# A change to a kernel

A Trainium2 kernel in raw Bass. Each change is traced through the code before it is run; then its result is given, and at the end why.

## The inputs

The reference program's inputs, by name, type and shape:

~~~text
x: float32 [8, 256, 256]
ctx_2048: float32 [8, 77, 512]
mask_BxS2_ik0: int32 [8, 77]
mask_BxS2_if0: int32 [8, 77]
L0_xattn_b: float32 [1]
L0_ffn_gate_w: float32 [256, 8]
L0_ffn_Wg: float32 [8, 256, 704]
L0_ffn_Wu: float32 [8, 256, 704]
L0_ffn_Wd: float32 [8, 704, 256]
L0_ffn_Sg: float32 [256, 352]
L0_ffn_Su: float32 [256, 352]
L0_ffn_Sd: float32 [352, 256]
L1_xattn_W_in: float32 [256, 256]
L1_xattn_b_in: float32 [256]
L1_xattn_g_res: float32 [256]
L1_xattn_g_init: float32 [512]
L1_ffn_gate_w: float32 [32, 256]
L1_ffn_e_bias: float32 [32]
L1_ffn_up_w: float32 [32, 128, 256]
L1_ffn_down_w: float32 [32, 256, 128]
L1_ffn_shared_up_w: float32 [512, 256]
L1_ffn_shared_down_w: float32 [256, 512]
~~~

## The kernel

This version passes the check below. Parts that the changes do not touch are left out, as marked.

~~~python
from contextlib import ExitStack
import numpy as np
import concourse.bass as bass
from concourse import mybir
F32 = mybir.dt.float32
BF16 = mybir.dt.bfloat16
I32 = mybir.dt.int32
U32 = mybir.dt.uint32
ALU = mybir.AluOpType
ACT = mybir.ActivationFunctionType
AX = mybir.AxisListType
P = 128
B, S, D = 8, 256, 256
NT = B * S // P
NG = NT // 4
GB = (0, 4, 8, 12, NT)
NR = len(GB) - 1
# ... lines 18 to 26 left out
TOPK = 6
RW = 300
RW0, TRASH0 = D + 4, NBLK * P + P
RK, RC, RT6 = D, D + 8, D + 40
NB1 = (B * S * TOPK + E1 * (P - 1)) // P
# ... lines 32 to 52 left out
def shape_constants():
    c = np.zeros((P, NC_ + RW + 4 * P), np.float32)
    c[:, NC_ + RW:] = (GB[3] * P + np.arange(4 * P)) * TOPK + TRASH
# ... lines 56 to 76 left out
    c[:, CT6:CT6 + NT] = (np.arange(NT)[None, :] * P + np.arange(P)[:, None]) * TOPK + TRASH
# ... lines 78 to 107 left out
class Lane:
    def __init__(self, e, signals):
        self.e, self.s, self.dry = e, signals, isinstance(e, Dry)
        self.count, self.met, self.order, self.copy, self.last = {}, {}, {}, None, None
# ... lines 112 to 123 left out
    def land(self, name, *key):
        return self.up(name, key, 16)
    def wait_ge(self, name, *key):
        if any(isinstance(k, int) and k < 0 for k in key):
            return
        value = self.s.at.get((self.copy, name, key), self.s.at.get((None, name, key)))
        if value is None:
            if not self.dry:
                raise KeyError((self.copy, name, key))
            return
        home = SHARED.get(name, name)
        if self.met.get(home, 0) < value:
            self.met[home] = value
            self.e.wait_ge(self.s.sem(home), value)
    def copies(self, number, limits, body):
        count, met, order, ends = dict(self.count), dict(self.met), dict(self.order), []
# ... lines 140 to 153 left out
        self.met = {k: min(m.get(k, 0) for _, m in ends) for k in ends[0][1]}
# ... lines 155 to 176 left out
OWN = (TOPK * GB[3] + E1) // 2
UNITS = [(c, g) for g in range(NR) for c in range(SC)]
GROUP = {i: g for g in range(NR) for i in range(GB[g], GB[g + 1])}
# ... lines 180 to 198 left out
READY = tuple(8 * g + 15 for g in range(NR - 1))
# ... lines 200 to 204 left out
for g_ in range(NR - 1):
# ... lines 206 to 246 left out
def build(nc, x, ctxt, vb, mask, plT, b0, gate0, w0, w0s, winT, b_in, g_res, g_init, gate1, e_bias, w1, consts, out):
# ... lines 248 to 252 left out
    DY1 = nc.dram_tensor("rows_out", (TRASH + B * S * TOPK, D), F32).ap()
    yd = DY[TRASH0:TRASH0 + B * S * 2, :].rearrange("(t p k) d -> t p k d", p=P, k=2)
    y6d = DY1[TRASH:TRASH + B * S * TOPK, :].rearrange("(t p k) d -> t p (k d)", p=P, k=TOPK)
    cxd = ctxt.rearrange("b k d -> k b d")
    with ExitStack() as st:
# ... lines 258 to 291 left out
        MEM = sb("MEM", [P, 38624])
# ... lines 293 to 296 left out
        ROOM = MEM[:, 23808:36904]
        CX = ROOM[0:KV, 0:4096].rearrange("k (b d) -> k b d", b=B)
        A = ROOM[:, 4096:8320]
        XNA = ROOM[:, 8320:12480].rearrange("p (t d) -> p t d", t=NT)
# ... lines 301 to 359 left out
        XR = MEM[:, 27904:27904 + NT * RW].rearrange("p (t c) -> p t c", t=NT)
# ... lines 361 to 408 left out
        def pe_program(q):
# ... lines 410 to 478 left out
            def router_turn(i, n):
# ... lines 480 to 483 left out
                for c in range(2):
                    t = e.transpose(PB[:, k, 256 + c * P:256 + (c + 1) * P], XNA[:, i, c * P:(c + 1) * P], ident)
# ... lines 486 to 517 left out
            def turn_x(n, nb):
                kind, i = item(n, nb)
                src = XS[:, i % 3, :] if kind == "b" else XNA[:, i, :] if i < EARLY else XLATE[:, i % 2, :]
# ... lines 521 to 583 left out
            def mid(g, name, b6, b7):
                a = GB[g]
# ... lines 586 to 612 left out
                if name == "t2":
                    q.wait_ge("q2", g)
                    for h, b in ((0, b6), (1, b7)):
                        idle(b)
                        for i in (a + 2 * h, a + 2 * h + 1):
                            for c in range(2):
                                t = e.transpose(PB[:, b, (2 * (i % 2) + c) * P:(2 * (i % 2) + c + 1) * P],
                                                XR[:, i, c * P:(c + 1) * P], ident)
# ... lines 621 to 676 left out
            def up1(n):
                c, g = UNITS[n]
                lo, hi = GB[g] * P, GB[g + 1] * P
# ... lines 680 to 687 left out
            def down1(n):
                c, g = UNITS[n]
                a, m = GB[g], GB[g + 1] - GB[g]
# ... lines 691 to 722 left out
            def up2(s):
# ... lines 724 to 727 left out
                q.wait_ge("drn", NR - 1)
# ... lines 729 to 773 left out
        def act_program(q):
            e = q.e
            e.dma_start(CX[:, 0:2, :], cxd[:, 0:2, :]).then_inc(*q.land("in_ctx0"))
            e.dma_start(MI, mask.rearrange("b k -> (b k)").partition_broadcast(P)).then_inc(*q.land("in_mask"))
            e.dma_start(PLI, plT).then_inc(*q.land("in_pl"))
            e.dma_start(GI, g_init[0:D].partition_broadcast(KV)).then_inc(*q.land("in_gi"))
            e.dma_start(CX[:, 2:B, :], cxd[:, 2:B, :]).then_inc(*q.land("in_ctx1"))
# ... lines 781 to 810 left out
            def router_rows(i):
                q.wait_ge("norm2", i // 4)
                e.activation(XNA[:, i, 0:D], X[:, i, :], ACT.Identity, bias=BX[:, i:i + 1],
# ... lines 814 to 855 left out
            def mid(g, name, b6=2, b7=3):
                a = GB[g]
                if name in ("q1", "q2"):
                    to = XQ if name == "q1" else XR[:, a:a + 4, 0:D]
# ... lines 860 to 907 left out
            def up1(n):
                c, g = UNITS[n]
                w = (GB[g + 1] - GB[g]) * P
# ... lines 911 to 929 left out
            def step(s, n_pairs):
                if 0 <= s - 2 < n_pairs:
# ... lines 932 to 934 left out
                    q.wait_ge("gy", NR - 1)
                    for b in (2 * r, 2 * r + 1):
                        if r < OWN:
                            q.wait_ge(f"yb{b % 16}", b - 16)
# ... lines 939 to 957 left out
            def end1(c):
# ... lines 959 to 961 left out
                for h in range(2):
                    i = GB[3] + 2 * h
                    q.wait_ge("total", h)
                    e.dma_start(od[:, i:i + 2, :], X[:, i:i + 2, :]).then_inc(*q.land("out_b", i))
            q.copies(number1, [2 * n for n in PAIRS], end1)
        def dve_program(q):
# ... lines 968 to 1197 left out
            e.reciprocal(XNA[:, :, D + 2], PR[:, 0, :]).then_inc(*q.mark("l0_v"))
            q.wait_ge(*q.last)
            e.scalar_tensor_tensor(XNA[:, :, D + 3], PR[:, 1, :], -1.0, XNA[:, :, D + 2], ALU.add, ALU.mult).then_inc(
# ... lines 1201 to 1260 left out
            e.tensor_copy(XNA[:, :, D], SF[:, 0, :])
            e.tensor_copy(XNA[:, :, D + 1], CC[:, CT0:CT0 + NT])
# ... lines 1263 to 1347 left out
            def norm2(g, name, scale, shift, *off):
                a, b = GB[g], GB[g + 1]
# ... lines 1350 to 1353 left out
            def mid(g, name, b6=2, b7=3):
                a, b = GB[g], GB[g + 1]
# ... lines 1356 to 1399 left out
            def route_init():
# ... lines 1401 to 1420 left out
                e.memset(XR[:, :, RT6:RW], 0.0).then_inc(*q.mark("mid_v"))
                q.wait_ge(*q.last)
                e.tensor_copy(XR[:, :, RT6], CC[:, CT6:CT6 + NT]).then_inc(*q.mark("mid_v"))
# ... lines 1424 to 1426 left out
            def picks(g):
# ... lines 1428 to 1463 left out
                top(scb, rep, TOPK)
                q.wait_ge(*q.last)
                e.tensor_tensor(smb, s32, rep[:, :, 0:32], ALU.is_gt).then_inc(*q.mark("smb", g))
            def shares(g):
                a, b = GB[g], GB[g + 1]
# ... lines 1469 to 1478 left out
                e.scalar_tensor_tensor(XR[:, a:b, RC:RC + 32], cmb, 2.5, bc(den, 32), ALU.mult, ALU.mult)
            def slots(g, b7):
                a, b = GB[g], GB[g + 1]
# ... lines 1482 to 1517 left out
                for i in range(a, b):
                    t = e.max(XR[:, i, RK:RK + 8], tt[:, i - a, :])
                t.then_inc(*q.mark("mid_v"))
                q.wait_ge(*q.last)
                e.tensor_copy(SLOT1[:, a:b, :], XR[:, a:b, RK:RK + 8]).then_inc(*q.mark("slot1", g))
# ... lines 1523 to 1556 left out
            def behind_blocks(g, name, *banks):
                mid(g, name, *banks)
                if name == "left":
                    pages_left(g)
                    if g == NR - 1:
# ... lines 1562 to 1564 left out
            def number_pages():
                q.wait_ge("base", NR - 1)
# ... lines 1567 to 1579 left out
            def down1(n):
                c, g = UNITS[n]
                a, m = GB[g], GB[g + 1] - GB[g]
# ... lines 1583 to 1635 left out
            def sum_rows(i):
                y = Y6[place(i)]
                q.wait_ge(f"l6_{place(i)}", i)
                e.tensor_tensor(y[:, 0:3 * D], y[:, 0:3 * D], y[:, 3 * D:6 * D], ALU.add).then_inc(*q.mark("l1_v"))
                q.wait_ge(*q.last)
                e.tensor_tensor(y[:, 0:D], y[:, 0:D], y[:, D:2 * D], ALU.add).then_inc(*q.mark("l1_v"))
                t = q.last
                yield
                q.wait_ge(*t)
                e.tensor_tensor(y[:, 0:D], y[:, 0:D], y[:, 2 * D:3 * D], ALU.add).then_inc(*q.mark("l1_v"))
                q.wait_ge(*q.last)
                q.wait_ge("drn", GROUP[i])
                e.tensor_tensor(X[:, i, :], X[:, i, :], y[:, 0:D], ALU.add).then_inc(*q.mark("sv", i))
                yield
            running = [None]
            def step(s, n_pairs):
                if s < 0:
                    q.wait_ge("tabe")
                    for j in range(4):
                        q.wait_ge(f"w1{j}", 8 * j + 7)
                for k in range(0 if s < 0 else s + 3, min(s + 4, n_pairs)):
                    if k % 2 == 0:
                        packed[k // 2] = four_experts(q, k // 2)
                    weights2(k)
                if s + 1 < n_pairs and (s + 1) % 2 == 0:
                    meta1((s + 1) // 2)
                if 0 <= s < n_pairs:
                    ht = HT1[:, s % 3, :, :].rearrange("p b c -> p (b c)")
                    q.wait_ge("brl", s)
                    e.tensor_tensor(ht, ht, PB[:, up_bank(s), 0:256], ALU.mult).then_inc(*q.mark("bh", s))
                if OWN <= s - 1 < n_pairs:
                    one_hot(s - 1)
                if s in SUM6:
                    running[0] = sum_rows(SUM6[s])
                    next(running[0])
                if s - 2 in SUM6:
                    whole(running[0])
                if s in (53, 54):
                    whole(sum_rows(s - 47))
            for s in range(-1, COMMON):
                step(s, 58)
            def end1(c):
                n_pairs = PAIRS[c]
                for s in range(COMMON, n_pairs + 2):
                    step(s, n_pairs)
                for i in range(9, NT, 2):
                    whole(sum_rows(i))
                    if i > GB[3]:
                        h = (i - GB[3]) // 2
                        q.wait_ge("sv", i)
                        q.wait_ge("sp", i - 1)
                        q.wait_ge("owned", h)
                        e.tensor_tensor(X[:, i - 1:i + 1, :], X[:, i - 1:i + 1, :],
                                        PB[:, 6 + h, :].rearrange("p (t d) -> p t d", t=2), ALU.add).then_inc(
                            *q.mark("total", h))
            q.copies(number1, [2 * n for n in PAIRS], end1)
        def pool_program(q):
            e = q.e
            e.memset(ONB[:], 1.0).then_inc(*q.mark("set", "onb"))
            e.memset(WK[:, 2512:3744], 0.0).then_inc(*q.mark("set", "kb0"))
            e.memset(SSW[:, :, NH * KV:], 0.0).then_inc(*q.mark("set", "pad"))
            e.memset(ZERO, 0.0).then_inc(*q.mark("set", "zero"))
            e.memset(SELA, 1.0).then_inc(*q.mark("set", "sela"))
            q.wait_ge("in_cc")
            e.tensor_scalar(CT2B, CC[:, CT2:CT2 + 2 * S], 1.0, 0.0, ALU.mult, ALU.add).then_inc(*q.mark("set", "ct2"))
            for n in range(NT + 7):
                if 0 <= n - 1 < NT:
                    i = n - 1
                    s = SS[:, i % 2, :, :]
                    q.wait_ge("mx", i)
                    e.tensor_tensor(s, s, M8[:].unsqueeze(2).broadcast_to([P, NH, KV]), ALU.subtract).then_inc(
                        *q.mark("s2", i))
                if 0 <= n - 3 < NT:
                    i = n - 3
                    q.wait_ge("o1", i)
                    e.tensor_tensor(X[:, i, :], X[:, i, :], OT.rearrange("p h d -> p (h d)"), ALU.add).then_inc(
                        *q.mark("o2", i))
            q.wait_ge("st", NT - 1)
            e.memset(HB[0:IR, :, 5 * P:6 * P], 0.0).then_inc(*q.mark("hb0"))
            q.wait_ge("slot0")
# ... lines 1716 to 1721 stand in the diff
            def scatter(n, nb):
                kind, i = item(n, nb)
                if kind == "b":
                    q.wait_ge("y", n)
                    q.wait_ge("to", n)
                    e.indirect_dma_start(
                        out=DY, out_offset=bass.IndirectOffsetOnAxis(ap=DEST[:, i:i + 1], axis=0),
                        in_=YS[:, i % 2, :], in_offset=None).then_inc(*q.land(f"ys{i % 2}", i))
            def rows_out(g, lo, hi):
                q.wait_ge("slot1", g)
# ... lines 1732 to 1737 stand in the diff
            def block_iteration(n, nb):
                scatter(n, nb)
                kind, i = item(n, nb)
                if kind == "b":
                    for g in range(2):
                        k = i - READY[g] - 8
                        if 0 <= k < 5 and (g == 0 or i < nb - 2):
                            rows_out(g, 5 * k, min(5 * k + 5, 24))
            for n in range(SPLIT - 1):
                block_iteration(n, NBLK)
            q.wait_ge("tab")
            number = e.value_load(TAB[0:1, NBLK:NBLK + 1], min_val=0, max_val=P)
            def end0(c):
                nb = BLOCKS[c]
                last, count = EARLY + nb - 1, EARLY + nb + LATE
                for n in range(SPLIT - 1, count):
                    block_iteration(n, nb)
                    if n == last:
                        e.memset(ONF, 1.0).then_inc(*q.mark("set1", "ones"))
                        rows_out(1, min(5 * (nb - 2 - READY[1] - 8), 24), 24)
                for g in range(2, NR):
                    rows_out(g, 0, 24)
            q.copies(number, BLOCKS, end0)
            def step(s, n_pairs):
                if 0 <= s - 2 < OWN:
                    r = s - 2
# ... lines 1764 to 1769 stand in the diff
            q.wait_ge("zeroed1", 12)
            for s in range(-1, OWN + 2):
                step(s, 58)
            for i in range(8, NT, 2):
                y = Y6[place(i)]
                q.wait_ge(f"l6_{place(i)}", i)
                e.tensor_tensor(y[:, 0:3 * D], y[:, 0:3 * D], y[:, 3 * D:6 * D], ALU.add).then_inc(*q.mark("set1"))
                for k in (1, 2):
                    q.wait_ge(*q.last)
                    e.tensor_tensor(y[:, 0:D], y[:, 0:D], y[:, k * D:(k + 1) * D], ALU.add).then_inc(*q.mark("set1"))
                q.wait_ge(*q.last)
                q.wait_ge("drn", GROUP[i])
                e.tensor_tensor(X[:, i, :], X[:, i, :], y[:, 0:D], ALU.add).then_inc(*q.mark("sp", i))
        def sp_program(q):
            e = q.e
            e.dma_start(X[:, 0:4, :], xd[:, 0:4, :]).then_inc(*q.land("in_x0"))
            e.dma_start(CC[:, 0:P], consts[:, 0:P]).then_inc(*q.land("in_id"))
            e.dma_start(B0[:], b0.partition_broadcast(P)).then_inc(*q.land("in_b0"))
            e.dma_start(CC[:, P:NC_], consts[:, P:NC_]).then_inc(*q.land("in_cc"))
            e.dma_start(VB[:, 0:2, :], vb[:, 0:2, :]).then_inc(*q.land("in_v0"))
            for g in range(1, NG):
                e.dma_start(X[:, 4 * g:4 * g + 4, :], xd[:, 4 * g:4 * g + 4, :]).then_inc(*q.land(f"in_x{g}"))
                if g == 2:
                    e.dma_start(VB[:, 2:B, :], vb[:, 2:B, :]).then_inc(*q.land("in_v1"))
            e.dma_start(EB[:], e_bias.partition_broadcast(P)).then_inc(*q.land("in_sm", 0))
            e.dma_start(GR[:], g_res).then_inc(*q.land("in_sm", 1))
            e.dma_start(G0[:], gate0).then_inc(*q.land("in_sm", 2))
            e.dma_start(G1[:], gate1).then_inc(*q.land("in_sm", 3))
            e.dma_start(DPA[KV:KV + 1, :, :], b_in.unsqueeze(0).unsqueeze(0).broadcast_to([1, B, D])).then_inc(
                *q.land("in_bin"))
            e.dma_start(WS[:], w0s).then_inc(*q.land("in_ws"))
            for j in range(2):
                e.dma_start(DW[:, 4 * j:4 * j + 4, :],
                            w0[4 * j:4 * j + 4, :, 4 * I0:WE].rearrange("e p c -> p e c")).then_inc(*q.land("in_dw", j))
            q.wait_ge("set", "zero")
            e.dma_start(DX.rearrange("(n p) d -> p n d", p=P), ZERO.unsqueeze(1).broadcast_to([P, NBLK, RW0])).then_inc(
                *q.land("zeroed"))
            for k in range(32):
                e.dma_start(DX1[1 + 4 * P * k:1 + 4 * P * (k + 1), :].rearrange("(n p) d -> p n d", p=P),
                            consts[:, NC_:NC_ + RW].unsqueeze(1).broadcast_to([P, 4, RW])).then_inc(*q.land("clear", k))
            def fetch(n, nb):
                kind, i = item(n, nb)
                if kind == "b":
                    for g in range(NG):
                        q.wait_ge(f"sent{g}", 4 * g + 3, 1)
                    q.wait_ge("tab")
                    if i >= 3:
                        q.wait_ge("tx", n - 3)
                        q.wait_ge("to", n - 3)
                    e.dma_start(XS[:, i % 3, :], DX[i * P:(i + 1) * P, :]).then_inc(*q.land(f"xs{i % 3}", i))
            regs = {}
            def up_weights(i, m, nb):
                if i < nb:
                    q.wait_ge("tab")
                    if i not in regs:
                        regs[i] = e.value_load(TAB[0:1, i:i + 1], min_val=0, max_val=E0 - 1)
                    q.wait_ge(f"up{m}", EARLY + i - 3 + m if i >= 3 - m else -1)
                    lo, hi = ((0, 7 * P), (7 * P, 11 * P))[m]
                    e.dma_start(UPW[m][i % (3 - m)],
                                w0[bass.ds(regs[i], 1), :, 0:4 * I0].rearrange("e p (k c) -> p (e k) c", k=2)[:, :, lo:hi]
                                ).then_inc(*q.land(f"uw{m}{i % (3 - m)}", i))
            def gather(g, last):
                q.wait_ge("gy", g - 1)
                q.wait_ge(f"ys{last % 2}", last)
                q.wait_ge(f"ys{(last - 1) % 2}", last - 1)
                for i in range(4):
                    e.dma_start(GY[:, i, :, :], yd[GB[g] + i]).then_inc(*q.land(f"ga{i}", GB[g] + i))
            def block_iteration(n, nb):
                i = n - EARLY
                if i == SUM_AT[2]:
                    gather(2, READY[2] - 1)
                if n + 3 < EARLY + nb:
                    fetch(n + 3, nb)
                if i < -1:
                    return
                if i == -1:
                    up_weights(0, 0, nb)
                    up_weights(0, 1, nb)
                    up_weights(1, 0, nb)
                else:
                    up_weights(i + 1, 1, nb)
                    up_weights(i + 2, 0, nb)
                if i == 4:
                    q.wait_ge("tx", EARLY - 1)
                    e.dma_start(WIN, winT).then_inc(*q.land("in_win"))
                if i in (6, 8, 10, 12):
                    lo = TRASH + (GB[3] + i // 2 - 3) * P * TOPK
                    e.dma_start(DY1[lo:lo + P * TOPK, :].rearrange("(p n) d -> p n d", p=P),
                                ZERO[:, 0:D].unsqueeze(1).broadcast_to([P, TOPK, D])).then_inc(*q.land("zeroed1", i))
                if i < BLOCKS[0] and i in GATHER:
                    gather(GATHER[i], READY[GATHER[i]] - 1)
            for n in range(SPLIT):
                block_iteration(n, NBLK)
            q.wait_ge("tab")
            number = e.value_load(TAB[0:1, NBLK:NBLK + 1], min_val=0, max_val=P)
            unloaded, first_regs = [], dict(regs)
            def load_expert(*after):
                if unloaded:
                    k = unloaded.pop(0)
                    q.wait_ge(*after)
                    e.dma_start(W1E[:, k, :], w1[SC + k]).then_inc(*q.land(f"w1{k // 8}", k))
            def up1(n):
                load_expert("u1", n)
                load_expert("u1", n)
            def end0(c):
                nb = BLOCKS[c]
                last = EARLY + nb - 1
                unloaded[:] = range(E1)
                regs.clear()
                regs.update(first_regs)
                for n in range(SPLIT, last + 1):
                    block_iteration(n, nb)
                q.wait_ge("dn", last)
                e.dma_start(W1S, w1[0:SC].rearrange("c p n -> p c n")).then_inc(*q.land("in_w1s"))
                gather(3, nb - 1)
                tail(nb, skip, skip, skip, skip, up1, skip)
            q.copies(number, BLOCKS, end0)
            q.wait_ge("pgs")
            number1 = e.value_load(PAGES, min_val=0, max_val=P)
            def fetch1(s):
                a = 2 * s % 12
                q.wait_ge("wi", NR - 1, 1)
                for g in range(NR):
                    q.wait_ge(f"rows{g}", GB[g + 1] - 1, TOPK - 1)
                q.wait_ge("bt", s - 6)
                q.wait_ge("mq", (s - 6) // 2)
                e.dma_start(XB[:, a:a + 2, :],
                            DX1[1 + 2 * s * P:1 + (2 * s + 2) * P, :].rearrange("(n p) d -> p n d", p=P)).then_inc(
                    *q.land(f"xb{s % 6}", s))
            def fetch6(i):
                if i < 10:
                    q.wait_ge("sv", i - 5)
                elif i > 12:
                    q.wait_ge("sv", i - 8)
                q.wait_ge("u1", len(UNITS) - 1)
                q.wait_ge("d1", len(UNITS) - 1)
                upto = min(TOPK * GB[GROUP[i] + 1] + E1, 2 * OWN) - 1
                for b in range(upto - 15, upto + 1):
                    q.wait_ge(f"yb{b % 16}", b)
                e.dma_start(Y6[place(i)], y6d[i]).then_inc(*q.land(f"l6_{place(i)}", i))
            def store(i):
                if i >= 8:
                    q.wait_ge("sp", i)
                q.wait_ge("sv", i + 1)
                e.dma_start(od[:, i:i + 2, :], X[:, i:i + 2, :]).then_inc(*q.land("out_a", i))
            fetched = 6
            for s in range(6):
                fetch1(s)
            def step(s, n_pairs, fetched):
                for k in range(fetched, min(s + 8, n_pairs + n_pairs % 2)):
                    fetch1(k)
                    fetched = k + 1
                if s in FETCH6:
                    fetch6(FETCH6[s])
                if s - 3 in SUM6 and SUM6[s - 3] % 2:
                    store(SUM6[s - 3] - 1)
                if s == 30:
                    q.wait_ge("d1", len(UNITS) - 1)
                    e.dma_start(TOKENS, consts[:, NC_ + RW:NC_ + RW + 4 * P]).then_inc(*q.land("in_tokens"))
                return fetched
            for s in range(-1, COMMON):
                fetched = step(s, 58, fetched)
            store(6)
            for i in range(8, NT):
                fetch6(i)
            def end1(c):
                n_pairs, k = PAIRS[c], fetched
                for s in range(COMMON, n_pairs):
                    k = step(s, n_pairs, k)
                for i in (8, 10):
                    store(i)
            q.copies(number1, [2 * n for n in PAIRS], end1)
            q.wait_ge("out_a", 10)
            q.wait_ge("out_b", NT - 2)
        at_ = [0]
        def room(n, w):
            a = at_[0]
            at_[0] += n * w
            return SCW[:, a:a + n * w].rearrange("p (t e) -> p t e", t=n)
        scb, rep = room(4, 40), room(4, 40)
        mx, sm2 = room(4, 16), room(4, 16)
        gs, gr = room(4, 12), room(4, 12)
        ga, gb = room(4, 8), room(4, 8)
        m8r = room(4, 8)
        cmb, tt, over = (MB1[:, a:a + 128].rearrange("p (t e) -> p t e", t=4) for a in (256, 384, 576))
        smb = MB1[:, 512:576].bitcast(BF16).rearrange("p (t e) -> p t e", t=4)
        wide = MB1[:, 704:832].rearrange("p (e m) -> p e m", e=E1)
        den = MB1[:, 832:836]
        for program in (pe_program, dve_program, act_program, pool_program, sp_program):
            program(Lane(Dry(), signals))
        with nc.Block() as block:
            @block.tensor
            def _(e):
                pe_program(Lane(e, signals))
            @block.vector
            def _(e):
                dve_program(Lane(e, signals))
            @block.scalar
            def _(e):
                act_program(Lane(e, signals))
            @block.gpsimd
            def _(e):
                pool_program(Lane(e, signals))
            @block.sync
            def _(e):
                sp_program(Lane(e, signals))
def rows(a):
    return np.moveaxis(a.reshape(*a.shape[:-2], 2, P, a.shape[-1]), -3, -2).reshape(*a.shape[:-2], P, -1)
def weights_l0(i):
# ... lines 1979 to 1981 left out
    w = [rows(np.concatenate([g, u[..., 5 * P:], u[..., 4 * P:5 * P], u[..., 0:4 * P]], -1)),
# ... lines 1983 to 1985 left out
    ws = [rows(np.asarray(i["L0_ffn_Sg"])), rows(np.asarray(i["L0_ffn_Su"])), s.reshape(P, -1)]
# ... lines 1987 to 1995 left out
    for c, h, to, a, m in SPANS:
# ... lines 1997 to 2026 left out
~~~

## The check

Each version is built for the chip and then run in the instruction-level simulator with its race detector on. The run must end, and the outputs must be finite and agree with the reference within bounds. A version can fail by a data race, a semaphore race, a deadlock, NaN or inf, wrong values, a read of memory that it has not written, or a refusal by the build. The simulator fills memory that was never written with NaN and refuses most reads of bytes that still belong to an earlier tile.

## Change 1, to the kernel above

~~~diff
--- before.py
+++ after.py
@@ -1716,6 +1716,7 @@
             q.wait_ge("zeroed")
             for i in range(NT):
                 for k in range(2):
+                    q.wait_ge(f"sent{max(i - 1, 0) // 4}", i - 1, k)
                     e.indirect_dma_start(
                         out=DX, out_offset=bass.IndirectOffsetOnAxis(ap=SLOT[:, k, i:i + 1], axis=0),
                         in_=XNA[:, i, :], in_offset=None).then_inc(*q.land(f"sent{i // 4}", i, k))
@@ -1732,6 +1733,8 @@
                 q.wait_ge("clear", 31)
                 for r in range(lo, hi):
                     i, j = GB[g] + r // TOPK, r % TOPK
+                    if r >= 2:
+                        q.wait_ge(f"rows{g}", GB[g] + (r - 2) // TOPK, (r - 2) % TOPK)
                     e.indirect_dma_start(
                         out=DX1, out_offset=bass.IndirectOffsetOnAxis(ap=SLOT1[:, i, j:j + 1], axis=0),
                         in_=XR[:, i, :], in_offset=None).then_inc(*q.land(f"rows{g}", i, j))
@@ -1764,6 +1767,7 @@
                     q.wait_ge("by", r)
                     q.wait_ge("mq", r // 2)
                     for b in (2 * r, 2 * r + 1):
+                        q.wait_ge(f"yb{(b - 2) % 16}", b - 2)
                         e.indirect_dma_start(
                             out=DY1, out_offset=bass.IndirectOffsetOnAxis(ap=DST[:, b:b + 1], axis=0),
                             in_=YB[b // 8 % 2][:, b % 8, :], in_offset=None).then_inc(*q.land(f"yb{b % 16}", b))
~~~

### Trace

1. The diff, in order.
 - Hunk 1, the layer-0 token scatter: before each indirect DMA `(i, k)`, Pool now waits on `sent{max(i - 1, 0) // 4}` for key `(i - 1, k)`. It reads SLOT and XNA and writes DX.
 - Hunk 2, `rows_out`: for `r >= 2`, Pool waits on `rows{g}` for the key of scatter `r - 2`. It reads SLOT1 and XR and writes DX1.
 - Hunk 3, Pool's `step`: before scatter `b`, Pool waits on `yb{(b - 2) % 16}` for key `b - 2`. It reads DST and YB and writes DY1.
 No buffer, shape or operand changes; each hunk adds waits only.

2. Key lookup. `wait_ge` returns when any integer key is negative, so hunk 1 at i=0 has key `(-1, k)` and emits nothing; `max(i - 1, 0)` only keeps the name legal. Hunk 3 at b=0 and 1 has keys -2 and -1 and also emits nothing. For r=2, hunk 2's key is `(GB[g] + 0, 0)`, which `land(f"rows{g}", i, j)` records. Every other key belongs to an earlier scatter in the same program, so no KeyError is seen. SHARED and `up` are left out.

3. Can a new wait deadlock? Each one names a DMA that Pool issued earlier in its own stream: `(i-1, k)` precedes `(i, k)`, `r-2` precedes `r`, `b-2` precedes `b`. Those DMAs need nothing later from Pool to finish. Their own preceding waits were already passed. No cycle closes.

4. Hunk 3 values. `land(f"yb{b % 16}", b)` gives scatters b and b+16 the same name. When b=2 waits on `yb0`, only scatter 0 has been issued there, so the target 16 is its full count. At b=18 the wait is on `yb0` for key 16, target 32. Had scatter 0 landed by then? The wait before b=2 already required 16 on `yb0`, and scatter 16 came later. So at most one scatter per name is in flight at each of these waits, and the target equals everything issued there. This hunk closes by its sixteen names.

5. Hunk 1 values. `land(f"sent{i // 4}", i, k)` adds 16 for each DMA, eight DMAs to a name: (0,0)=16, (0,1)=32, (1,0)=48, up to (3,1)=128.
 - i=0: (0,0) and (0,1) are issued with no wait between them, both on `sent0`.
 - i=1, k=0: the new wait is `sent0 >= 16`, and 32 increments can be outstanding.
 - Question: does 16 mean that (0,0) has landed? The Trainium skill's DMA page says that an SWDGE transfer gets its increments from 16 engines that finish independently, and that with two DMAs in flight on one semaphore a wait for the first count can pass on a mixture of both. So ten increments of (0,0) and six of (0,1) meet this wait.

6. Could the Pool queue order the two scatters? That same page says that DMAs through one engine are not write-ordered and that nothing orders them across the 16 engines. Issue order therefore does not repair the count.

7. Later trips. i=1, k=1 waits for 32 while (0,0), (0,1) and (1,0) are issued, 48 in total: again ambiguous. i=3, k=1 waits for (2,1)=96 with 112 issued. i=4, k=0 waits for (3,0)=112 on `sent0` with (3,1) also possibly in flight. On `sent0`, only i=4, k=1 waits for 128, the full total. The existing consumer, `fetch`, waits for `4 * g + 3, 1`, which is that full total and so is unambiguous. The new intermediate targets are of a different kind.

8. Hunk 2 repeats the shape. With g=0, r=0 and r=1 are issued on `rows0`, then r=2 waits for 16 with 32 possible. At r=23 the wait is for scatter 21, value 352, with scatter 22 taking the issued total to 368. The existing wait in `fetch1` names only the last scatter, `GB[g + 1] - 1, TOPK - 1`.

9. Does any data depend on the early release? The waits only throttle issue; DX and DX1 consumers still wait for full totals, and no source is overwritten on the strength of a new wait. Values, finiteness and data ordering stay as they were. The fault is in the semaphore use itself.

10. Forecast: hunk 3 is sound, but hunks 1 and 2 wait for partial counts on a semaphore with two unordered DMAs in flight. The first is met at i=1, k=0 on `sent0 >= 16`, and it is present on every schedule in the form of the code. A race detector that checks which increments can meet a wait should report a semaphore race there, before any output is compared.

Verdict before the run: it fails with a semaphore race (chance of passing: 10 in 100).

### Result

The version failed with a semaphore race.

~~~text
SemaphoreRace: Pool (I-20771) waits for semaphore $176 s_sent0 >= 16, which can be met by Pool (I-20765) (incremented it to 16) and also by Pool (I-20768) (incremented it to 32): on hardware the wait may pass after either.
~~~

## Trying a fix

Step 5 found this, and step 8 its twin in `rows_out`: I-20771 is the `sent0 >= 16` wait at i=1, k=0, while I-20765 is scatter (0,0) and I-20768 is (0,1). Each wait must count every scatter already issued on its name, so scatters should go in pairs.

~~~diff
--- before.py
+++ after.py
@@ -1717,5 +1717,5 @@
             for i in range(NT):
                 for k in range(2):
-                    q.wait_ge(f"sent{max(i - 1, 0) // 4}", i - 1, k)
+                    q.wait_ge(f"sent{max(i - 1, 0) // 4}", i - 1, 1)
                     e.indirect_dma_start(
                         out=DX, out_offset=bass.IndirectOffsetOnAxis(ap=SLOT[:, k, i:i + 1], axis=0),
@@ -1734,6 +1734,6 @@
                 for r in range(lo, hi):
                     i, j = GB[g] + r // TOPK, r % TOPK
-                    if r >= 2:
-                        q.wait_ge(f"rows{g}", GB[g] + (r - 2) // TOPK, (r - 2) % TOPK)
+                    if r >= 2 and r % 2 == 0:
+                        q.wait_ge(f"rows{g}", GB[g] + (r - 1) // TOPK, (r - 1) % TOPK)
                     e.indirect_dma_start(
                         out=DX1, out_offset=bass.IndirectOffsetOnAxis(ap=SLOT1[:, i, j:j + 1], axis=0),
~~~

Before (1,0) Pool waits for 32, all that was issued on `sent0`; at k=1 `met` suppresses the repeat. At even r the target likewise counts scatters 0 to r-1, and the next increments follow the wait. Each stream keeps at most two scatters in flight, and no semaphore is added. Every awaited scatter is already issued, so no cycle closes. The remaining risk is `SHARED`, left out: were two `rows` names joined there, interleaved groups could race again. Chance of passing: 88 in 100.

The patched version passed the check.

The run confirms that the two patched waits and the whole version pass; it was not run on a chip. Hunk 3 was not tested alone. The patch cures the fault but gives up the sliding window: both scatters of a pair must land before the next pair. The cause's "must count every scatter already issued" is too strict: an uncounted increment ordered after the counted ones is also safe. The forecast's `SHARED` risk was a guess about left-out lines, and the printed calls of `rows_out` issue the groups one after another, not interleaved. The bound of two scatters in flight holds for each semaphore name: at a change of group r=0 and r=1 wait for no earlier scatter, so the last pair of one group and the first pair of the next can be in flight together. Pairs are also not the only safe form, since hunk 3 keeps its sliding window by using separate names.

## Why change 1 failed

The Trainium skill's DMA page gives the rule: with two DMAs in flight on one semaphore, a wait for the first count can pass on a mixture of their engines' increments. Before the change no intermediate wait stood here; `fetch` and `fetch1` waited only for full totals.

On a chip the wait can pass early too, but those two consumers still waited for full totals, so data harm is not shown; not run.

The trace in hindsight. Step 5 decided it. Step 4's clearing of the `yb` hunk agrees with the pass, since the patched version leaves that hunk unchanged.

Step 8's second fault was not reached by the first message, and no run showed it alone; the patched version waits at even r for scatter r-1 and does not have it. Recounts hold: 128 for (3,1), 112 issued at i=3, k=1, and 352 against 368 at r=23. Step 9's view that data stays ordered was not tested by the failing run. Step 2 left SHARED and `up` unseen; the message confirms the count of 16 per DMA on `s_sent0`.

To carry over. When a wait for an intermediate count is added to a DMA stream, check which DMAs can be in flight on that semaphore at the wait; the target must equal everything issued there so far, unless the uncounted increments are ordered after the counted ones.
